# A change to a kernel

A Trainium2 kernel in raw Bass. Each change is traced through the code before it is run; then its result is given, and at the end why.

## The inputs

From the reference program:

~~~python
kernel_name = 'mk_xattn_ffn_d1_seqx_r4_4917d7'
~~~

The reference program's inputs, by name, type and shape:

~~~text
x: float32 [16, 256, 256]
ctx_768: float32 [16, 256, 192]
L0_xattn_w_q: float32 [256, 1024]
L0_xattn_w_k: float32 [192, 1024]
L0_xattn_w_v: float32 [192, 1024]
L0_xattn_w_o: float32 [1024, 256]
L0_xattn_b_o: float32 [256]
L0_ffn_router_w: float32 [256, 8]
L0_ffn_router_b: float32 [8]
L0_ffn_w1: float32 [8, 256, 1024]
L0_ffn_b1: float32 [8, 1024]
L0_ffn_w2: float32 [8, 1024, 256]
L0_ffn_b2: float32 [8, 256]
~~~

## The kernel

This version passes the check below. Parts that the changes do not touch are left out, as marked.

~~~python
from contextlib import ExitStack
import concourse.bass as bass
from concourse import mybir
F32 = mybir.dt.float32
F32R = mybir.dt.float32r
BF16 = mybir.dt.bfloat16
I32 = mybir.dt.int32
ALU = mybir.AluOpType
ACT = mybir.ActivationFunctionType
AX = mybir.AxisListType
P = 128
B, S, D = 16, 256, 256
CD = 192
HD = 64
INNER = 1024
PAIRS = INNER // P
ST = S // P
DC = D // P
NE, HID = 8, 1024
HC = HID // P
N = B * S
CAP = -(-N * 5 // (NE * 4))
ET = CAP // P
EPS = 1e-5
SCALE = HD ** -0.5
BIG = 65536.0
ID, GATE = D, D + 1
ROW = D + 1 + NE
HALF = CAP // 2
PERIODS = B * PAIRS // 2
PER_B = PAIRS // 2
UNITS = 4
XRING = 4
TURNS = -(-ET // 2)
TURN_AFTER = (3, 5, 7)
WSPLITS = 4
SPLITS = [(0, 0, 256), (1, 0, 256), (0, 256, 512), (1, 256, 512), (0, 512, 1024), (1, 512, 1024)]
VSPLITS = [(2, 0, 512), (2, 512, 1024), (3, 0, 512), (3, 512, 1024)]
assert CAP == ET * P and CAP % 2 == 0 and HALF <= 512
def timeline():
    def steps(names, n):
        return [(name, n) for name in names.split()]
    xt, q, k = "xt xt_hi xt_lo", "q q_hi q_lo", "k k_hi k_lo"
    half = ("inv0 norm0 norm1", "inv1 norm2 norm3")
# ... lines 45 to 125 left out
def w_piece(w, cut):
    n = w.shape[1] // (WSPLITS // 2)
    return w[:, cut * n:(cut + 1) * n, :]
TIMELINE = timeline()
WORK_BANKS = 3
TURN_BANK = (4, 0, 1, 4)
APART = {("x2t", B - 2): 2, ("logits", B - 2): 3, ("pos", B - 2): 4, ("logits", B - 1): 4}
GATHER = ((2, 3), (0, 1))
UP_BANK = (6, 2)
WORKS = [(s.removesuffix("_most"), n) for s, n in TIMELINE
         if s in ("xt", "q", "k", "v", "pv", "o_most", "x2t", "logits", "pos")
         or s == "o" and n < ST * (B - 1)]
WORKS = [w for w in WORKS if w not in APART]
WORK_READ = {"xt": "xt_lo", "q": "q_lo", "k": "k_lo", "v": "v_sb", "pv": "a_lo", "o": "x2", "x2t": "x2t_sb",
             "logits": "biased", "pos": "slots"}
def build(nc, x, ctxt, wq, wk, wv, wo, bo, rw, rb, w1, b1, w2, b2, out):
    es = ExitStack()
    with es:
        sems = {}
        def sem(name):
            if name not in sems:
                sems[name] = es.enter_context(nc.semaphore("s_" + name))
            return sems[name]
        def sb(stack, name, shape, dt=F32):
            return stack.enter_context(nc.sbuf_tensor(name, [P, *shape], dt))
        psum = es.enter_context(nc.psum_tensor("psum", [P, 8, 512], F32))
        table = nc.dram_tensor("slot_table", [NE * CAP, ROW], F32, kind="Internal").ap()
        ident = sb(es, "ident", [P])
# ... lines 154 to 207 left out
        before = sb(rest, "before", [NE], BF16)
# ... lines 209 to 212 left out
        late = es.enter_context(ExitStack())
        w1r, w2r = sb(late, "w1r", [DC, HID]), sb(late, "w2r", [HC, D])
        w1h, w1l, w2h, w2l = [], [], [], []
        for r in range(2):
            w1h.append(sb(late, f"w1h{r}", [DC, HID], F32R))
            w1l.append(sb(late, f"w1l{r}", [DC, HID], F32R))
            w2h.append(sb(late, f"w2h{r}", [HC, D], F32R))
            w2l.append(sb(late, f"w2l{r}", [HC, D], F32R))
        hidh, hidl = (sb(late, n, [HC, CAP], F32R) for n in ("hidh", "hidl"))
        hid = sb(late, "hid", [2, CAP])
        bufh, bufl = (sb(late, n, [2, DC, CAP], F32R) for n in ("bufh", "bufl"))
        rows = sb(late, "rows", [2, ET, ROW])
        rowi = sb(late, "rowi", [2, ET], I32)
        y = sb(late, "y", [2, ET, D])
        b2_all = sb(late, "b2_all", [NE, D])
        flat = lambda t: t.rearrange("p a b s -> p (a b s)") if len(t.shape) == 4 else t
        spread_hi = [xth[:, h, :, :] for h in range(2)]
        spread_lo = [xtl[:, h, :, :] for h in range(2)]
        onehot = [[flat(a[:, :, :, :])[:, 0:CAP] for a in pair] for pair in ((qh, ql), (kh, kl))]
        numbers_i, numbers = v[:, 0, 0, 0:CAP].bitcast(I32), v[:, 0, 1, 0:CAP]
        base_rows = prob[:, 0, :, :, :].rearrange("p u t s -> p (u t s)")[:, 0:ET * D]\
# ... lines 234 to 236 left out
        vraw = [flat(prob[:, 1, 0:2, :, :]), flat(v[:, 1, 1, :])]
        def piece(which, lo, hi, place):
            if which == 3:
                half, part = lo // 512, slice(lo // P, hi // P)
                return wo_raw[:, half, :, :], woh[:, part, :], wol[:, part, :]
            return (place.rearrange("p (k n) -> p k n", k=2), (wqh, wkh, wvh)[which][:, :, lo:hi],
                    (wql, wkl, wvl)[which][:, :, lo:hi])
        def pieces(at):
            return piece(*SPLITS[at], raw[at])
        def vpieces(at):
            return piece(*VSPLITS[at], vraw[at % 2])
        out_rows = out
        block = es.enter_context(nc.Block())
        def all_scattered(eng):
            for r in range(3):
                eng.wait_ge(sem(f"scatter{r}"), 16 * 2 * ST * ((B + 2 - r) // 3))
        def all_stored(eng):
            eng.wait_ge(sem("spare_clear"), 16)
            for r in range(2):
                eng.wait_ge(sem(f"x2_out{r}"), 16 * B // 2)
        def rows_ready(eng, e):
            if e == 0:
                eng.wait_ge(sem("rows_first"), 16)
            else:
                eng.wait_ge(sem(f"rows_in{e % 2}"), 16 * ((e + 1) // 2))
        @block.sync
        def _(sp):
            def load_x(b):
                if b >= XRING:
                    sp.wait_ge(sem("x2"), ST * (b - XRING + 1))
                sp.dma_start(xin[:, b % XRING, :, :], x[b].rearrange("(t p) d -> p t d", p=P))\
                  .then_inc(sem(f"x_in{b % XRING}"), 16)
            def load_ctx(b):
                if b >= 2:
                    sp.wait_ge(sem("ctx"), b - 1)
                cols = slice(b * S, (b + 1) * S)
                sp.dma_start(c0[:, b % 2, :], ctxt[0:P, cols]).then_inc(sem(f"ctx_in{b % 2}"), 16)
                for h in range(2):
                    sp.dma_start(c1[h * HD:(h + 1) * HD, b % 2, :], ctxt[P:CD, cols])\
                      .then_inc(sem(f"ctx_in{b % 2}"), 16)
            def load_piece(which, lo, hi, dst, done):
                w = (wq, wk, wv, wo)[which]
                if which == 0:
                    sp.dma_start(dst, w[:, lo:hi].rearrange("(k p) n -> p k n", p=P)).then_inc(sem(done), 16)
                elif which == 3:
                    sp.dma_start(dst, w[lo:hi, :].rearrange("(k p) n -> p k n", p=P)).then_inc(sem(done), 16)
                else:
                    sp.dma_start(dst[:, 0, :], w[0:P, lo:hi]).then_inc(sem(done), 16)
                    for h in range(2):
                        sp.dma_start(dst[h * HD:(h + 1) * HD, 1, :], w[P:CD, lo:hi]).then_inc(sem(done), 16)
            def load_split(at):
                load_piece(*SPLITS[at], pieces(at)[0], f"w_in{at}")
            def load_vsplit(at):
                load_piece(*VSPLITS[at], vpieces(at)[0], f"v_in{at}")
# ... lines 291 to 314 left out
            sp.dma_start(out_rows[N:N + CAP, :].rearrange("(s p) w -> p s w", p=P),
                         blank[:, :, 0:D]).then_inc(sem("spare_clear"), 16)
            def load_w(e):
                if e >= 1:
                    sp.wait_ge(sem("wsplit_hi"), WSPLITS * e)
                    sp.wait_ge(sem("wsplit_lo"), WSPLITS * e)
                sp.dma_start(w1r[:, :, :], w1[e].rearrange("(k p) n -> p k n", p=P)).then_inc(sem("w1_in"), 16)
                sp.dma_start(w2r[:, :, :], w2[e].rearrange("(k p) n -> p k n", p=P)).then_inc(sem("w2_in"), 16)
            def load_rows(e):
                if e == 0:
                    sp.dma_start(rows[:, 0, :, D:ROW], table[0:CAP, D:ROW].rearrange("(s p) w -> p s w", p=P))\
                      .then_inc(sem("rows_first"), 16)
                    return
                if e >= 2:
                    sp.wait_ge(sem("y"), ET * (e - 1))
                sp.dma_start(rows[:, e % 2, :, :],
                             table[e * CAP:(e + 1) * CAP, :].rearrange("(s p) w -> p s w", p=P))\
                  .then_inc(sem(f"rows_in{e % 2}"), 16)
            def load_base():
                for r in range(3):
                    sp.wait_ge(sem(f"scatter{r}"), 16 * 2 * ST * ((B - r) // 3))
                sp.wait_ge(sem("turn"), UNITS * (PERIODS - 1))
                sp.dma_start(base_rows, table[0:CAP, 0:D].rearrange("(s p) w -> p s w", p=P))\
                  .then_inc(sem("base_in"), 16)
            for b in range(B):
                if b + 3 < B:
                    load_ctx(b + 3)
# ... lines 342 to 358 left out
            for e in range(2, NE):
                load_w(e)
                if e + 1 < NE:
                    load_rows(e + 1)
            sp.wait_ge(sem("added"), 16 * ET * NE)
        @block.gpsimd
        def _(pool):
            done = [0]
            def link(ins):
                done[0] += 1
                ins.then_inc(sem("pool"), 1)
                pool.wait_ge(sem("pool"), done[0])
            def link_as(name, ins):
                ins.then_inc(sem(name), 1)
                told[name] = told.get(name, 0) + 1
                pool.wait_ge(sem(name), told[name])
# ... lines 375 to 405 left out
            def vsplit(w):
                pool.wait_ge(sem(f"v_in{w}"), 48 if VSPLITS[w][0] == 2 else 16)
                whole, head, rest_ = vpieces(w)
                link(pool.tensor_copy(head, whole))
                pool.tensor_tensor(rest_, whole, head.bitcast(F32), ALU.subtract).then_inc(sem("vsplit"), 1)
            def split_w(piece):
                part, cut = divmod(piece, WSPLITS // 2)
                pool.wait_ge(sem("wsplit_hi"), piece + 1)
                pool.tensor_tensor(w_piece((w1l, w2l)[part][0], cut), w_piece((w1r, w2r)[part], cut),
                                   w_piece((w1h, w2h)[part][0], cut).bitcast(F32), ALU.subtract)\
                    .then_inc(sem("wsplit_lo"), 1)
            def residual(b):
                pool.wait_ge(sem("const_in"), 48)
                pool.wait_ge(sem("ln1"), b + 1)
                for t in range(ST):
                    link_as("residual", pool.tensor_tensor(xin[:, b % XRING, t, :], xin[:, b % XRING, t, :],
                                                           bo_all[:, :], ALU.add))
# ... lines 423 to 438 left out
            def iota():
                pool.wait_ge(sem("pv"), PERIODS - PER_B)
                link(pool.iota(numbers_i, pattern=[[1, CAP]], base=1, channel_multiplier=0))
                link_as("iota", pool.tensor_copy(numbers, numbers_i))
            def row_lo(b):
                at = b - (B - 2)
                pool.wait_ge(sem("row_hi"), at + 1)
                link_as("row_lo", pool.tensor_tensor(spread_lo[at], row[:, b % 3, :, 0:D], spread_hi[at].bitcast(F32),
                                                     ALU.subtract))
# ... lines 448 to 488 left out
                pool.wait_ge(sem("rowi"), e + 1)
# ... lines 490 to 498 left out
        def _(pe):
            work = {w: n for n, w in enumerate(WORKS)}
            def bank(stage, n):
                if (stage, n) in APART:
                    pe.wait_ge(sem("exp"), UNITS * PERIODS)
                    pe.wait_ge(sem("probt"), UNITS * PERIODS - 1)
                    return psum[:, APART[stage, n], :]
                at = work[stage, n]
                if at >= WORK_BANKS:
                    s, m = WORKS[at - WORK_BANKS]
                    pe.wait_ge(sem(WORK_READ[s]), m + 1)
                return psum[:, 5 + at % WORK_BANKS, :]
            def products(dst, terms):
                for j, (lhs, rhs) in enumerate(terms):
                    mm = pe.matmul(dst, lhs, rhs, start=(j == 0), stop=(j == len(terms) - 1))
                return mm
            def warm(at):
                for j in range(at):
                    pe.transpose(psum[:, 4, j % 4 * P:(j % 4 + 1) * P], ident[:, :], ident[:, :])
            def xt(b):
                dst = bank("xt", b)
                pe.wait_ge(sem("ln1"), b + 1)
                for k in range(DC):
                    for t in range(ST):
                        mm = pe.transpose(dst[:, k * S + t * P:k * S + (t + 1) * P],
                                          xn[:, t, k * P:(k + 1) * P], ident[:, :])
                mm.then_inc(sem("xt"), 1)
            def q(n):
                b, dst = n // 4, bank("q", n)
                pe.wait_ge(sem("xt_lo"), b + 1)
                if n <= 2:
                    pe.wait_ge(sem("split_lo"), 2 * n + 1)
                for cc in range(2):
                    cols = slice((n % 4 * 2 + cc) * P, (n % 4 * 2 + cc + 1) * P)
                    mm = products(dst[:, cc * S:(cc + 1) * S],
                                  [(w[:, k, cols], a[:, b % 2, k, :]) for k in range(DC)
                                   for w, a in ((wqh, xth), (wqh, xtl), (wql, xth))])
                mm.then_inc(sem("q"), 1)
# ... lines 537 to 548 left out
            def v_(n):
                b, half, t = n // 4, n % 4 // 2, n % 2
                dst = bank("v", n)
                pe.wait_ge(sem("ctx"), b + 1)
                if n in (0, 2):
                    pe.wait_ge(sem("vsplit"), 1 if n == 0 else 2)
                cols, tt = slice(half * 512, half * 512 + 512), slice(t * P, (t + 1) * P)
                products(dst, [(c0h[:, b % 2, tt], wvh[:, 0, cols]), (c0l[:, b % 2, tt], wvh[:, 0, cols]),
                               (c0h[:, b % 2, tt], wvl[:, 0, cols]), (c1s[:, b % 2, tt], wvh[:, 1, cols]),
                               (c1s[:, b % 2, tt], wvl[:, 1, cols])]).then_inc(sem("v"), 1)
# ... lines 559 to 617 left out
            def o_most(n):
                o(n, range(PAIRS - 2))
            def o_(n):
                o(n, range(PAIRS - 2, PAIRS) if n >= ST * (B - 1) else range(PAIRS))
            def x2t_(b):
                dst = bank("x2t", b)
                pe.wait_ge(sem("ln2"), b + 1)
                for k in range(DC):
                    for t in range(ST):
                        mm = pe.transpose(dst[:, k * S + t * P:k * S + (t + 1) * P],
                                          row[:, b % 3, t, k * P:(k + 1) * P], ident[:, :])
                mm.then_inc(sem("x2t"), 1)
            def logits_of(dst, t):
                for k in range(DC):
                    for h in range(2):
                        r = slice(h * HD, (h + 1) * HD)
                        mm = pe.matmul(dst[r, t * NE:(t + 1) * NE], x2t[:, k, t * P + h * HD:t * P + (h + 1) * HD],
                                       rwt[:, k, :], start=(k == 0), stop=(k == DC - 1))
                return mm
            def logits(b):
                dst = bank("logits", b)
                pe.wait_ge(sem("x2t_sb"), b + 1)
                for t in range(ST):
                    mm = logits_of(dst, t)
                mm.then_inc(sem("logits"), 1)
            def x2t_part(n):
                b, t = divmod(n, ST)
                pe.wait_ge(sem("centered"), t + 1)
                pe.wait_ge(sem("probt"), UNITS * PERIODS - 1)
                for k in range(DC):
                    mm = pe.transpose(psum[:, t, k * P:(k + 1) * P], row[:, b % 3, t, k * P:(k + 1) * P], ident[:, :])
                mm.then_inc(sem("x2t_part"), 1)
            def logits_part(n):
                b, t = divmod(n, ST)
                dst = bank("logits", b) if t == 0 else psum[:, APART["logits", b], :]
                pe.wait_ge(sem("x2t_part_sb"), t + 1)
                pe.wait_ge(sem("slots"), b)
                mm = logits_of(dst, t)
                if t == ST - 1:
                    mm.then_inc(sem("logits"), 1)
# ... lines 658 to 683 left out
            def pos(b):
                dst = bank("pos", b)
                pe.wait_ge(sem("chosen"), b + 1)
                products(dst[:, 0:NE], [(upto[:, :], chosen[:, 0, :]), (ones[:, :], before[:, :])])
                products(dst[:, NE:2 * NE], [(upto[:, :], chosen[:, 1, :]), (ones[:, :], chosen[:, 0, :]),
                                             (ones[:, :], before[:, :])]).then_inc(sem("pos"), 1)
            pe.wait_ge(sem("ident"), 1)
            steps = dict(warm=warm, xt=xt, q=q, k=k, v=v_, scores=scores, pv=pv, o=o_, o_most=o_most, x2t=x2t_, logits=logits, pos=pos,
                         x2t_part=x2t_part, logits_part=logits_part, base=base, spread=spread,
                         turn0=lambda m: turn(m, 0), turn1=lambda m: turn(m, 1), turn2=lambda m: turn(m, 2),
                         turn3=lambda m: turn(m, 3))
            for stage, n in TIMELINE:
                if stage in steps:
                    steps[stage](n)
            def turn_rows(e, u):
                rows_ready(pe, e)
                at = TURNS * (e - 1) + u
                pe.wait_ge(sem("buf_lo"), max(2, at + 1))
                for s in range(2 * u, min(2 * u + 2, ET)):
                    for kk in range(DC):
                        col = (s - 2 * u) * D + kk * P
                        mm = pe.transpose(psum[:, at % 2, col:col + P],
                                          rows[:, e % 2, s, kk * P:(kk + 1) * P], ident[:, :])
                mm.then_inc(sem("turn_rows"), 1)
            def up(e):
                r = e % 2
                pe.wait_ge(sem("buf_lo"), 2 + TURNS * e if e else 1)
                pe.wait_ge(sem("wsplit_lo"), WSPLITS * e + WSPLITS // 2)
                for j in range(HC):
                    at = HC * e + j
                    if at >= 2:
                        pe.wait_ge(sem("gelu"), at - 1)
                    cols = slice(j * P, (j + 1) * P)
                    for half in range(2):
                        hs = slice(half * HALF, (half + 1) * HALF)
                        if at == 0 and half == 1:
                            pe.wait_ge(sem("buf_lo"), 2)
                        mm = products(psum[:, UP_BANK[at % 2] + half, 0:HALF],
                                      [(w[:, kk, cols], a[:, r, kk, hs]) for kk in range(DC)
                                       for w, a in ((w1h[r], bufh), (w1h[r], bufl), (w1l[r], bufh))])
                    mm.then_inc(sem("up"), 1)
                    if 1 <= e < NE - 1 and j in TURN_AFTER:
                        turn_rows(e + 1, TURN_AFTER.index(j))
            def down(e):
                r = e % 2
                pe.wait_ge(sem("wsplit_lo"), WSPLITS * (e + 1))
                for s in range(ET):
                    at = ET * e + s
                    if at >= 2:
                        pe.wait_ge(sem("y"), at - 1)
                    ss = slice(s * P, (s + 1) * P)
                    dst = psum[:, 4 + at % 2, 0:D]
                    for j in range(HC):
                        if s == 0:
                            pe.wait_ge(sem("hid_lo"), HC * e + j + 1)
                        for m, (a, w) in enumerate(((hidh, w2h[r]), (hidh, w2l[r]), (hidl, w2h[r]))):
                            mm = pe.matmul(dst, a[:, j, ss], w[:, j, :], start=(j == 0 and m == 0),
                                           stop=(j == HC - 1 and m == 2))
                    mm.then_inc(sem("down"), 1)
                    if e == 0 and s < TURNS:
                        turn_rows(1, s)
            for e in range(NE):
                up(e)
                down(e)
        @block.scalar
        def _(act):
            copy = lambda dst, src, **kw: act.activation(dst, src, ACT.Copy, **kw)
            def work_bank(stage, n):
                if (stage, n) in APART:
                    return psum[:, APART[stage, n], :]
                return psum[:, 5 + WORKS.index((stage, n)) % WORK_BANKS, :]
            def split(w):
                act.wait_ge(sem(f"w_in{w}"), 48 if SPLITS[w][0] in (1, 2) else 16)
                whole, head, _ = pieces(w)
                copy(head, whole).then_inc(sem("split_hi"), 1)
            def xt(b):
                act.wait_ge(sem("xt"), b + 1)
                if b >= 2:
                    act.wait_ge(sem("q"), 4 * (b - 1))
                copy(xth[:, b % 2, :, :], work_bank("xt", b).rearrange("p (k s) -> p k s", k=DC))\
                    .then_inc(sem("xt_hi"), 1)
            def q(n):
                act.wait_ge(sem("q"), n + 1)
                if n >= 2:
                    act.wait_ge(sem("scores"), 4 * (n - 1))
                copy(qh[:, n % 2, :, :], work_bank("q", n).rearrange("p (c s) -> p c s", c=2), scale=SCALE)\
                    .then_inc(sem("q_hi"), 1)
            def k(n):
                act.wait_ge(sem("k"), n + 1)
                if n >= 2:
                    act.wait_ge(sem("scores"), 4 * (n - 1))
                copy(kh[:, n % 2, :, :], work_bank("k", n).rearrange("p (c s) -> p c s", c=2))\
                    .then_inc(sem("k_hi"), 1)
            def v_(n):
                b, half, t = n // 4, n % 4 // 2, n % 2
                act.wait_ge(sem("v"), n + 1)
                if n <= 4:
                    act.wait_ge(sem("split_lo"), (1, 2, 3, 4, 6)[n])
                if n == 5:
                    act.wait_ge(sem("vsplit"), 2)
                if b >= 2:
                    act.wait_ge(sem("pv"), PER_B * (b - 1))
                copy(v[:, b % 2, t, half * 512:half * 512 + 512], work_bank("v", n)).then_inc(sem("v_sb"), 1)
            def exps(m, u):
                act.wait_ge(sem("max"), UNITS * m + u + 1)
                if m == 1 and u == 0:
                    act.wait_ge(sem("vsplit"), 1)
                if m >= 2:
                    act.wait_ge(sem("turn"), UNITS * (m - 2) + u + 1)
                for qb in range(ST):
                    last = act.activation(prob[:, m % 2, u, qb, :], psum[:, u, qb * S:(qb + 1) * S], ACT.Exp,
                                          bias=negmax[:, m % 2, u, qb:qb + 1],
                                          accum_out=total[:, m % 2, u, qb:qb + 1])
                last.then_inc(sem("exp"), 1)
            def turn(m, u):
                act.wait_ge(sem("turn"), UNITS * m + u + 1)
                if m == 1 and u == 0:
                    act.wait_ge(sem("split_lo"), 5)
                if m >= 2:
                    act.wait_ge(sem("pv"), m - 1)
                copy(probt[:, m % 2, u, :, :], psum[:, TURN_BANK[u], :].rearrange("p (k s) -> p k s", k=ST))\
                    .then_inc(sem("probt"), 1)
            def pv(m):
                b, c = divmod(2 * m, PAIRS)
                act.wait_ge(sem("pv"), m + 1)
                if m == PER_B:
                    act.wait_ge(sem("vsplit"), 4)
                if b >= 2:
                    act.wait_ge(sem("o"), ST * (b - 1))
                copy(ah[:, b % 2, c:c + 2, :], work_bank("pv", m).rearrange("p (c s) -> p c s", c=2))\
                    .then_inc(sem("a_hi"), 1)
            def x2t_(b):
                act.wait_ge(sem("x2t"), b + 1)
                if b >= 1:
                    act.wait_ge(sem("logits"), b)
                copy(x2t[:, :, :], work_bank("x2t", b).rearrange("p (k s) -> p k s", k=DC))\
                    .then_inc(sem("x2t_sb"), 1)
            def x2t_part(n):
                b, t = divmod(n, ST)
                act.wait_ge(sem("x2t_part"), t + 1)
                act.wait_ge(sem("logits"), b)
                copy(x2t[:, :, t * P:(t + 1) * P], psum[:, t, 0:DC * P].rearrange("p (k s) -> p k s", k=DC))                    .then_inc(sem("x2t_part_sb"), 1)
            def scale(b):
                act.wait_ge(sem("ln2_rstd"), b + 1)
                act.wait_ge(sem("x2t_part"), ST)
                for t in range(ST):
                    last = act.activation(row[:, b % 3, t, 0:D], row[:, b % 3, t, 0:D], ACT.Copy,
                                          scale=rstd["ln2"][:, t:t + 1])
                last.then_inc(sem("ln2"), 1)
            def row_hi(b):
                act.wait_ge(sem("ln2"), b + 1)
                act.wait_ge(sem("q"), PERIODS)
                copy(spread_hi[b - (B - 2)], row[:, b % 3, :, 0:D]).then_inc(sem("row_hi"), 1)
            def gate(b):
                act.wait_ge(sem("shifted"), b + 1)
                act.activation(lexp[:, :, :], lshift[:, :, :], ACT.Exp).then_inc(sem("gate_exp"), 1)
            def split_w(e, piece):
                r, part, cut = e % 2, *divmod(piece, WSPLITS // 2)
                if e == 0:
                    act.wait_ge(sem(("k", "v")[part]), (PERIODS, 4 * B)[part])
                act.wait_ge(sem(("w1_in", "w2_in")[part]), 16 * (e + 1))
                if e >= 2:
                    act.wait_ge(sem("down"), ET * (e - 1))
                if e == 1 and piece == 0:
                    act.wait_ge(sem("slots"), B)
                    all_scattered(act)
                    all_stored(act)
                copy(w_piece((w1h, w2h)[part][r], cut), w_piece((w1r, w2r)[part], cut))\
                    .then_inc(sem("wsplit_hi"), 1)
# ... lines 853 to 857 left out
                         copy2=lambda m: turn(m, 2), copy3=lambda m: turn(m, 3))
            for stage, n in TIMELINE:
                if stage in steps:
                    steps[stage](n)
            def gathered(half):
                act.wait_ge(sem("spread"), half + 1)
                for kk in range(DC):
                    last = copy(bufh[:, 0, kk, half * HALF:(half + 1) * HALF], psum[:, GATHER[half][kk], 0:HALF])
                last.then_inc(sem("buf_hi"), 1)
            def turn_rows(e, u):
                at, s0, s1 = TURNS * (e - 1) + u, 2 * u, min(2 * u + 2, ET)
                act.wait_ge(sem("turn_rows"), at + 1)
                if e >= 2:
                    act.wait_ge(sem("up"), HC * (e - 1))
                src = psum[:, at % 2, :].rearrange("p (s k c) -> p k s c", k=DC, c=P)
                for kk in range(DC):
                    last = copy(bufh[:, e % 2, kk, s0 * P:s1 * P].rearrange("p (s c) -> p s c", c=P),
                                src[:, kk, 0:s1 - s0, :])
                last.then_inc(sem("buf_hi"), 1)
            for half in range(2):
                gathered(half)
            act.wait_ge(sem("b1_in"), 16)
            for e in range(NE):
                for j in range(HC):
                    at = HC * e + j
                    act.wait_ge(sem("up"), at + 1)
                    if at >= 2:
                        act.wait_ge(sem("hid_lo"), at - 1)
                    act.activation(hid[:, at % 2, :].rearrange("p (a s) -> p a s", a=2),
                                   psum[:, UP_BANK[at % 2]:UP_BANK[at % 2] + 2, 0:HALF], ACT.Gelu,
                                   bias=b1t[:, e, j:j + 1]).then_inc(sem("gelu"), 1)
                    if 1 <= e < NE - 1 and j in TURN_AFTER:
                        turn_rows(e + 1, TURN_AFTER.index(j))
                if e + 1 < NE:
                    for piece in range(WSPLITS):
                        split_w(e + 1, piece)
                        if e == 0 and piece < TURNS:
                            turn_rows(1, piece)
        @block.vector
        def _(dve):
            done = [0]
            def link(ins):
                done[0] += 1
                ins.then_inc(sem("dve"), 1)
                dve.wait_ge(sem("dve"), done[0])
            def work_bank(stage, n):
                if (stage, n) in APART:
                    return psum[:, APART[stage, n], :]
                return psum[:, 5 + WORKS.index((stage, n)) % WORK_BANKS, :]
            def rest_of(dst, whole, head):
                return dve.tensor_tensor(dst, whole, head.bitcast(F32), ALU.subtract)
            def ln_stats(which, n, src):
                if n >= 1:
                    dve.wait_ge(sem(f"{which}_rstd"), n)
                for t in range(ST):
                    last = dve.bn_stats(stats[:, t, :], src(t))
                link(last)
                for t in range(ST):
                    last = dve.bn_aggr(mean_var[which][:, t, :], stats[:, t, :])
                last.then_inc(sem(f"{which}_var"), 1)
            def ln_apply(which, n, src, dst):
                dve.wait_ge(sem(f"{which}_rstd"), n + 1)
                for t in range(ST):
                    last = dve.tensor_scalar(dst(t), src(t), mean_var[which][:, t, 0:1], rstd[which][:, t:t + 1],
                                             ALU.subtract, ALU.mult)
                last.then_inc(sem(which), 1)
            def split(w):
                dve.wait_ge(sem("split_hi"), w + 1)
                whole, head, rest_ = pieces(w)
                rest_of(rest_, whole, head).then_inc(sem("split_lo"), 1)
            def ln1_stats(b):
                dve.wait_ge(sem(f"x_in{b % XRING}"), 16 * (b // XRING + 1))
                ln_stats("ln1", b, lambda t: xin[:, b % XRING, t, :])
            def ln1(b):
                if b >= 1:
                    dve.wait_ge(sem("xt"), b)
                ln_apply("ln1", b, lambda t: xin[:, b % XRING, t, :], lambda t: xn[:, t, :])
            def xt(b):
                dve.wait_ge(sem("xt_hi"), b + 1)
                rest_of(xtl[:, b % 2, :, :], work_bank("xt", b).rearrange("p (k s) -> p k s", k=DC),
                        xth[:, b % 2, :, :]).then_inc(sem("xt_lo"), 1)
            def q(n):
                dve.wait_ge(sem("q_hi"), n + 1)
                dve.scalar_tensor_tensor(ql[:, n % 2, :, :], work_bank("q", n).rearrange("p (c s) -> p c s", c=2),
                                         SCALE, qh[:, n % 2, :, :].bitcast(F32), ALU.mult, ALU.subtract)\
                   .then_inc(sem("q_lo"), 1)
            def k(n):
                dve.wait_ge(sem("k_hi"), n + 1)
                rest_of(kl[:, n % 2, :, :], work_bank("k", n).rearrange("p (c s) -> p c s", c=2),
                        kh[:, n % 2, :, :]).then_inc(sem("k_lo"), 1)
            def maxima(m, u):
                dve.wait_ge(sem("scores"), UNITS * m + u + 1)
                dve.tensor_reduce(negmax[:, m % 2, u, :], psum[:, u, :].rearrange("p (q s) -> p q s", q=ST),
                                  AX.X, ALU.max, negate=True).then_inc(sem("max"), 1)
            def inverse(m, half):
                dve.wait_ge(sem("exp"), UNITS * m + 2 * (half + 1))
                dve.reciprocal(invtot[:, m % 2, 2 * half:2 * half + 2, :], total[:, m % 2, 2 * half:2 * half + 2, :])\
                   .then_inc(sem("inv"), 1)
            def norm(m, u):
                dve.wait_ge(sem("inv"), 2 * m + u // 2 + 1)
                for qb in range(ST):
                    last = dve.tensor_scalar(prob[:, m % 2, u, qb, :], prob[:, m % 2, u, qb, :],
                                             invtot[:, m % 2, u, qb:qb + 1], None, ALU.mult)
                last.then_inc(sem("norm"), 1)
            def pv(m):
                b, c = divmod(2 * m, PAIRS)
                dve.wait_ge(sem("a_hi"), m + 1)
                if m == PER_B:
                    dve.wait_ge(sem("table_clear"), 16 * NE)
                    dve.wait_ge(sem("spare_clear"), 16)
                rest_of(al[:, b % 2, c:c + 2, :], work_bank("pv", m).rearrange("p (c s) -> p c s", c=2),
                        ah[:, b % 2, c:c + 2, :]).then_inc(sem("a_lo"), 1)
            def o(n):
                b, t = divmod(n, ST)
                dve.wait_ge(sem("o"), n + 1)
                if t == 0:
                    dve.wait_ge(sem("residual"), ST * (b + 1))
                    if b >= 2:
                        dve.wait_ge(sem(f"x2_out{b % 2}"), 16 * (b // 2))
                dve.tensor_tensor(x2[:, b % 2, t, :], work_bank("o", n)[:, 0:D], xin[:, b % XRING, t, :], ALU.add)\
                   .then_inc(sem("x2"), 1)
            def ln2_stats(b):
                dve.wait_ge(sem("x2"), ST * (b + 1))
                ln_stats("ln2", b, lambda t: x2[:, b % 2, t, :])
            def stat(n):
                b, t = divmod(n, ST)
                dve.wait_ge(sem("x2"), n + 1)
                dve.wait_ge(sem("ln2_rstd"), b)
                link(dve.bn_stats(stats[:, t, :], x2[:, b % 2, t, :]))
                dve.bn_aggr(mean_var["ln2"][:, t, :], stats[:, t, :]).then_inc(sem("stat"), 1)
            def center(n):
                b, t = divmod(n, ST)
                dve.wait_ge(sem("stat"), t + 1)
                dve.wait_ge(sem(f"scatter{b % 3}"), 16 * 2 * ST * (b // 3))
                dve.tensor_scalar(row[:, b % 3, t, 0:D], x2[:, b % 2, t, :], mean_var["ln2"][:, t, 0:1], None,
                                  ALU.subtract).then_inc(sem("centered"), 1)
            def ln2(b):
                if b >= 3:
                    dve.wait_ge(sem(f"scatter{b % 3}"), 16 * 2 * ST * (b // 3))
                ln_apply("ln2", b, lambda t: x2[:, b % 2, t, :], lambda t: row[:, b % 3, t, 0:D])
# ... lines 998 to 1012 left out
            def shift(b):
                dve.wait_ge(sem("biased"), b + 1)
                link(dve.tensor_reduce(lmax[:, :], logit[:, :, :], AX.X, ALU.max))
                dve.tensor_tensor(lshift[:, :, :], logit[:, :, :], lmax[:, :].unsqueeze(2).to_broadcast([P, ST, NE]),
                                  ALU.subtract).then_inc(sem("shifted"), 1)
            def gate(b):
                dve.wait_ge(sem("gate_exp"), b + 1)
                link(dve.tensor_reduce(lsum[:, :], lexp[:, :, :], AX.X, ALU.add))
                link(dve.reciprocal(linv[:, :], lsum[:, :]))
                dve.tensor_tensor(gates[:, :, :], lexp[:, :, :],
                                  linv[:, :].unsqueeze(2).to_broadcast([P, ST, NE]), ALU.mult)\
                   .then_inc(sem("gates"), 1)
            def compare(b):
                dve.wait_ge(sem("biased"), b + 1)
                shape = [P, ST, NE, NE]
                other = logit[:, :, :].unsqueeze(2).to_broadcast(shape)
                own = logit[:, :, :].unsqueeze(3).to_broadcast(shape)
                for t in range(ST):
                    dve.tensor_tensor(above[:, t], other[:, t], own[:, t], ALU.is_gt)
                    last = dve.tensor_tensor(equal[:, t], other[:, t], own[:, t], ALU.is_equal)
                last.then_inc(sem("compared"), 1)
            def rank_(b):
                shape = [P, ST, NE, NE]
                dve.wait_ge(sem("compared"), b + 1)
                link(dve.tensor_tensor(equal[:, :, :, :], equal[:, :, :, :],
                                       lower[:, :, :].unsqueeze(1).to_broadcast(shape), ALU.mult))
                link(dve.tensor_tensor(above[:, :, :, :], above[:, :, :, :], equal[:, :, :, :], ALU.add))
                link(dve.tensor_reduce(rank[:, :, :], above[:, :, :, :], AX.X, ALU.add))
                dve.tensor_scalar(chosen[:, :, :], rank[:, :, :], 2.0, None, ALU.is_lt).then_inc(sem("chosen"), 1)
            def slot_(b):
                dve.wait_ge(sem("pos"), b + 1)
                count = work_bank("pos", b)[:, 0:ST * NE].rearrange("p (t e) -> p t e", t=ST)
                dve.tensor_tensor(slot[:, :, :], count, slot0[:, :].unsqueeze(1).to_broadcast([P, ST, NE]), ALU.add)
                dve.scalar_tensor_tensor(valid[:, :, :], count, float(CAP), chosen[:, :, :], ALU.is_le, ALU.mult)\
                   .then_inc(sem("slots"), 1)
            def high(b):
                dve.wait_ge(sem("slots"), b + 1)
                dve.scalar_tensor_tensor(highkey[:, :, :], slot[:, :, :], 1.0, valid[:, :, :], ALU.add, ALU.mult)\
                   .then_inc(sem("high"), 1)
            def onehot_(b):
                at = b - (B - 2)
                dve.wait_ge(sem("high"), at + 1)
                dve.wait_ge(sem("scores"), UNITS * PERIODS)
                dve.wait_ge(sem("iota"), 1)
                for t in range(ST):
                    last = dve.tensor_scalar(onehot[at][t], numbers, highkey[:, t, 0:1], None, ALU.is_equal)
                last.then_inc(sem("onehot"), 1)
            def keys(b):
                dve.wait_ge(sem("slots"), b + 1)
# ... lines 1062 to 1067 left out
                if b < B - 2:
                    last = dve.scalar_tensor_tensor(highkey[:, :, :], slot[:, :, :], 1.0, valid[:, :, :], ALU.add,
                                                    ALU.mult)
                last.then_inc(sem("keys"), 1)
            def pick_(b):
                dve.wait_ge(sem("keys"), b + 1)
# ... lines 1074 to 1081 left out
                dve.tensor_copy(picki[:, b % 3, :, :], pick[:, :, :]).then_inc(sem("picks"), 1)
            def split_w(e, piece):
                r, part, cut = e % 2, *divmod(piece, WSPLITS // 2)
                dve.wait_ge(sem("wsplit_hi"), WSPLITS * e + piece + 1)
                rest_of(w_piece((w1l, w2l)[part][r], cut), w_piece((w1r, w2r)[part], cut),
                        w_piece((w1h, w2h)[part][r], cut)).then_inc(sem("wsplit_lo"), 1)
            steps = dict(split_lo=split, ln1=ln1, xt_lo=xt, w_rest=lambda piece: split_w(0, piece), q_lo=q, k_lo=k, max0=lambda m: maxima(m, 0), max1=lambda m: maxima(m, 1),
                         max2=lambda m: maxima(m, 2), max3=lambda m: maxima(m, 3), a_lo=pv, x2add=o,
# ... lines 1090 to 1094 left out
            for stage, n in TIMELINE:
                if stage in steps:
                    steps[stage](n)
            def gathered(half):
                dve.wait_ge(sem("buf_hi"), half + 1)
                for kk in range(DC):
                    part = lambda a: a[:, 0, kk, half * HALF:(half + 1) * HALF]
                    last = rest_of(part(bufl), psum[:, GATHER[half][kk], 0:HALF], part(bufh))
                last.then_inc(sem("buf_lo"), 1)
            def turn_rows(e, u):
                at, s0, s1 = TURNS * (e - 1) + u, 2 * u, min(2 * u + 2, ET)
                dve.wait_ge(sem("buf_hi"), 2 + at + 1)
                src = psum[:, at % 2, :].rearrange("p (s k c) -> p k s c", k=DC, c=P)
                for kk in range(DC):
                    part = lambda a: a[:, e % 2, kk, s0 * P:s1 * P].rearrange("p (s c) -> p s c", c=P)
                    last = rest_of(part(bufl), src[:, kk, 0:s1 - s0, :], part(bufh))
                last.then_inc(sem("buf_lo"), 1)
            def row_numbers(e):
                rows_ready(dve, e)
                if e >= 2:
                    dve.wait_ge(sem("added"), 16 * ET * (e - 1))
                dve.tensor_copy(rowi[:, e % 2, :], rows[:, e % 2, :, ID]).then_inc(sem("rowi"), 1)
            def split_hid(at):
                j = at % HC
                dve.wait_ge(sem("gelu"), at + 1)
                if j == 0 and at:
                    dve.wait_ge(sem("down"), ET * (at // HC))
                dve.tensor_copy(hidh[:, j, :], hid[:, at % 2, :]).then_inc(sem("hid_hi"), 1)
                dve.wait_ge(sem("hid_hi"), at + 1)
                rest_of(hidl[:, j, :], hid[:, at % 2, :], hidh[:, j, :]).then_inc(sem("hid_lo"), 1)
            def weigh(e, s):
                dve.wait_ge(sem("down"), ET * e + s + 1)
                if e >= 2 and s == 0:
                    dve.wait_ge(sem("added"), 16 * ET * (e - 1))
                link(dve.tensor_tensor(y[:, e % 2, s, :], psum[:, 4 + (ET * e + s) % 2, 0:D], b2_all[:, e, :], ALU.add))
                dve.tensor_scalar(y[:, e % 2, s, :], y[:, e % 2, s, :], rows[:, e % 2, s, GATE + e:GATE + e + 1],
                                  None, ALU.mult).then_inc(sem("y"), 1)
            for half in range(2):
                gathered(half)
            pick_(B - 1)
            for e in range(NE):
                for j in range(HC):
                    split_hid(HC * e + j)
                    if 1 <= e < NE - 1 and j in TURN_AFTER:
                        turn_rows(e + 1, TURN_AFTER.index(j))
                row_numbers(e)
                if e == 0:
                    dve.wait_ge(sem("b2_in"), 16)
                for s in range(ET):
                    if e + 1 < NE and s < WSPLITS:
                        split_w(e + 1, s)
                    weigh(e, s)
                    if e == 0 and s < TURNS:
                        turn_rows(1, s)
def kernel(x, ctx_768, L0_xattn_w_q, L0_xattn_w_k, L0_xattn_w_v, L0_xattn_w_o, L0_xattn_b_o,
           L0_ffn_router_w, L0_ffn_router_b, L0_ffn_w1, L0_ffn_b1, L0_ffn_w2, L0_ffn_b2):
    import numpy as np
    import concourse.bacc as bacc
    from concourse.bass_utils import run_bass_kernel_spmd as run
    ins = {
        "x": x,
        "ctxt": np.asarray(ctx_768).reshape(N, CD).T,
        "wq": L0_xattn_w_q, "wk": L0_xattn_w_k, "wv": L0_xattn_w_v, "wo": L0_xattn_w_o, "bo": L0_xattn_b_o,
        "rw": L0_ffn_router_w, "rb": L0_ffn_router_b, "w1": L0_ffn_w1,
        "b1": np.asarray(L0_ffn_b1).reshape(NE, HC, P).transpose(2, 0, 1),
        "w2": L0_ffn_w2, "b2": L0_ffn_b2,
    }
    nc = bacc.Bacc("TRN2", target_bir_lowering=False, num_devices=1)
    arrays, args = {}, []
    for name, a in ins.items():
        a = np.ascontiguousarray(a)
        arrays[f"in_{name}"] = a
        args.append(nc.dram_tensor(f"in_{name}", a.shape, F32, kind="ExternalInput").ap())
    args.append(nc.dram_tensor("out_rows", (N + CAP, D), F32, kind="ExternalOutput").ap())
    build(nc, *args)
    r = run(nc, [arrays], core_ids=[0])
    return r.results[0]["out_rows"][:N].reshape(B, S, D)
~~~

## The check

Each version is built for the chip and then run in the instruction-level simulator with its race detector on. The run must end, and the outputs must be finite and agree with the reference within bounds. A version can fail by a data race, a semaphore race, a deadlock, NaN or inf, wrong values, a read of memory that it has not written, or a refusal by the build. The simulator fills memory that was never written with NaN and refuses most reads of bytes that still belong to an earlier tile. The race detector takes semaphore waits and drains, with what follows from them, as order. Queue order serves between TensorE's matmuls and transposes, except in the row-tile case below; on another engine it does not order a compute instruction's write after an earlier compute instruction's read, whatever the distance. It also counts as data races, when nothing orders them, two engines on one PSUM bank and 32-partition quadrant, reads included; two matmuls from different row tiles of one tiling mode into one bank and quadrant; and two Pool instructions in which different Q7 cores both read or both write the same 16 partitions, the cores being counted from each operand's start partition. A wait on an engine's compute instruction covers its earlier compute instructions. Most reads of SBUF or PSUM bytes last written under another tensor's name are refused, padding included.

## Change 1, to the kernel above

~~~diff
--- before.py
+++ after.py
@@ -31,8 +31,11 @@
 PER_B = PAIRS // 2
 UNITS = 4
 XRING = 4
-TURNS = -(-ET // 2)
-TURN_AFTER = (3, 5, 7)
+SQ = 32
+GROUPS = P // SQ
+SQUARE_AFTER = (1, 2)
+HEAD_AFTER = (3, 4)
+REST_AFTER = (5, 6)
 WSPLITS = 4
 SPLITS = [(0, 0, 256), (1, 0, 256), (0, 256, 512), (1, 256, 512), (0, 512, 1024), (1, 512, 1024)]
 VSPLITS = [(2, 0, 512), (2, 512, 1024), (3, 0, 512), (3, 512, 1024)]
@@ -221,7 +224,9 @@
         hidh, hidl = (sb(late, n, [HC, CAP], F32R) for n in ("hidh", "hidl"))
         hid = sb(late, "hid", [2, CAP])
         bufh, bufl = (sb(late, n, [2, DC, CAP], F32R) for n in ("bufh", "bufl"))
-        rows = sb(late, "rows", [2, ET, ROW])
+        blocks = sb(late, "blocks", [DC, CAP // SQ, SQ])
+        turned = sb(late, "turned", [DC, CAP])
+        rows = sb(late, "rows", [2, ET, ROW - D])
         rowi = sb(late, "rowi", [2, ET], I32)
         y = sb(late, "y", [2, ET, D])
         b2_all = sb(late, "b2_all", [NE, D])
@@ -321,15 +326,21 @@
                 sp.dma_start(w1r[:, :, :], w1[e].rearrange("(k p) n -> p k n", p=P)).then_inc(sem("w1_in"), 16)
                 sp.dma_start(w2r[:, :, :], w2[e].rearrange("(k p) n -> p k n", p=P)).then_inc(sem("w2_in"), 16)
             def load_rows(e):
-                if e == 0:
-                    sp.dma_start(rows[:, 0, :, D:ROW], table[0:CAP, D:ROW].rearrange("(s p) w -> p s w", p=P))\
-                      .then_inc(sem("rows_first"), 16)
-                    return
+                done = "rows_first" if e == 0 else f"rows_in{e % 2}"
                 if e >= 2:
                     sp.wait_ge(sem("y"), ET * (e - 1))
                 sp.dma_start(rows[:, e % 2, :, :],
-                             table[e * CAP:(e + 1) * CAP, :].rearrange("(s p) w -> p s w", p=P))\
-                  .then_inc(sem(f"rows_in{e % 2}"), 16)
+                             table[e * CAP:(e + 1) * CAP, D:ROW].rearrange("(s p) w -> p s w", p=P))\
+                  .then_inc(sem(done), 16)
+                if e == 0:
+                    return
+                if e >= 2:
+                    sp.wait_ge(sem("turned"), DC * (e - 1))
+                squares = table[e * CAP:(e + 1) * CAP, 0:D].rearrange("(c i) (k g j) -> k g i c j", i=SQ, k=DC, g=GROUPS)
+                for k in range(DC):
+                    for g in range(GROUPS):
+                        sp.dma_start(blocks[g * SQ:(g + 1) * SQ, k, :, :], squares[k, g])\
+                          .then_inc(sem("blocks_in"), 16)
             def load_base():
                 for r in range(3):
                     sp.wait_ge(sem(f"scatter{r}"), 16 * 2 * ST * ((B - r) // 3))
@@ -695,19 +706,9 @@
             for stage, n in TIMELINE:
                 if stage in steps:
                     steps[stage](n)
-            def turn_rows(e, u):
-                rows_ready(pe, e)
-                at = TURNS * (e - 1) + u
-                pe.wait_ge(sem("buf_lo"), max(2, at + 1))
-                for s in range(2 * u, min(2 * u + 2, ET)):
-                    for kk in range(DC):
-                        col = (s - 2 * u) * D + kk * P
-                        mm = pe.transpose(psum[:, at % 2, col:col + P],
-                                          rows[:, e % 2, s, kk * P:(kk + 1) * P], ident[:, :])
-                mm.then_inc(sem("turn_rows"), 1)
             def up(e):
                 r = e % 2
-                pe.wait_ge(sem("buf_lo"), 2 + TURNS * e if e else 1)
+                pe.wait_ge(sem("buf_lo"), 2 + DC * e if e else 1)
                 pe.wait_ge(sem("wsplit_lo"), WSPLITS * e + WSPLITS // 2)
                 for j in range(HC):
                     at = HC * e + j
@@ -722,8 +723,6 @@
                                       [(w[:, kk, cols], a[:, r, kk, hs]) for kk in range(DC)
                                        for w, a in ((w1h[r], bufh), (w1h[r], bufl), (w1l[r], bufh))])
                     mm.then_inc(sem("up"), 1)
-                    if 1 <= e < NE - 1 and j in TURN_AFTER:
-                        turn_rows(e + 1, TURN_AFTER.index(j))
             def down(e):
                 r = e % 2
                 pe.wait_ge(sem("wsplit_lo"), WSPLITS * (e + 1))
@@ -740,8 +739,6 @@
                             mm = pe.matmul(dst, a[:, j, ss], w[:, j, :], start=(j == 0 and m == 0),
                                            stop=(j == HC - 1 and m == 2))
                     mm.then_inc(sem("down"), 1)
-                    if e == 0 and s < TURNS:
-                        turn_rows(1, s)
             for e in range(NE):
                 up(e)
                 down(e)
@@ -864,16 +861,11 @@
                 for kk in range(DC):
                     last = copy(bufh[:, 0, kk, half * HALF:(half + 1) * HALF], psum[:, GATHER[half][kk], 0:HALF])
                 last.then_inc(sem("buf_hi"), 1)
-            def turn_rows(e, u):
-                at, s0, s1 = TURNS * (e - 1) + u, 2 * u, min(2 * u + 2, ET)
-                act.wait_ge(sem("turn_rows"), at + 1)
+            def head_rows(e, k):
+                act.wait_ge(sem("turned"), DC * (e - 1) + k + 1)
                 if e >= 2:
                     act.wait_ge(sem("up"), HC * (e - 1))
-                src = psum[:, at % 2, :].rearrange("p (s k c) -> p k s c", k=DC, c=P)
-                for kk in range(DC):
-                    last = copy(bufh[:, e % 2, kk, s0 * P:s1 * P].rearrange("p (s c) -> p s c", c=P),
-                                src[:, kk, 0:s1 - s0, :])
-                last.then_inc(sem("buf_hi"), 1)
+                copy(bufh[:, e % 2, k, :], turned[:, k, :]).then_inc(sem("buf_hi"), 1)
             for half in range(2):
                 gathered(half)
             act.wait_ge(sem("b1_in"), 16)
@@ -886,13 +878,13 @@
                     act.activation(hid[:, at % 2, :].rearrange("p (a s) -> p a s", a=2),
                                    psum[:, UP_BANK[at % 2]:UP_BANK[at % 2] + 2, 0:HALF], ACT.Gelu,
                                    bias=b1t[:, e, j:j + 1]).then_inc(sem("gelu"), 1)
-                    if 1 <= e < NE - 1 and j in TURN_AFTER:
-                        turn_rows(e + 1, TURN_AFTER.index(j))
+                    if 1 <= e < NE - 1 and j in HEAD_AFTER:
+                        head_rows(e + 1, HEAD_AFTER.index(j))
                 if e + 1 < NE:
                     for piece in range(WSPLITS):
                         split_w(e + 1, piece)
-                        if e == 0 and piece < TURNS:
-                            turn_rows(1, piece)
+                        if e == 0 and 1 <= piece <= DC:
+                            head_rows(1, piece - 1)
         @block.vector
         def _(dve):
             done = [0]
@@ -1101,19 +1093,20 @@
                     part = lambda a: a[:, 0, kk, half * HALF:(half + 1) * HALF]
                     last = rest_of(part(bufl), psum[:, GATHER[half][kk], 0:HALF], part(bufh))
                 last.then_inc(sem("buf_lo"), 1)
-            def turn_rows(e, u):
-                at, s0, s1 = TURNS * (e - 1) + u, 2 * u, min(2 * u + 2, ET)
-                dve.wait_ge(sem("buf_hi"), 2 + at + 1)
-                src = psum[:, at % 2, :].rearrange("p (s k c) -> p k s c", k=DC, c=P)
-                for kk in range(DC):
-                    part = lambda a: a[:, e % 2, kk, s0 * P:s1 * P].rearrange("p (s c) -> p s c", c=P)
-                    last = rest_of(part(bufl), src[:, kk, 0:s1 - s0, :], part(bufh))
-                last.then_inc(sem("buf_lo"), 1)
+            def square_rows(e, k):
+                dve.wait_ge(sem("blocks_in"), 16 * GROUPS * (DC * (e - 1) + k + 1))
+                if e >= 2:
+                    dve.wait_ge(sem("buf_lo"), 2 + DC * (e - 1))
+                dve.transpose(turned[:, k, :], blocks[:, k, :, :].rearrange("p c j -> p (c j)"))\
+                   .then_inc(sem("turned"), 1)
+            def rest_rows(e, k):
+                dve.wait_ge(sem("buf_hi"), 2 + DC * (e - 1) + k + 1)
+                rest_of(bufl[:, e % 2, k, :], turned[:, k, :], bufh[:, e % 2, k, :]).then_inc(sem("buf_lo"), 1)
             def row_numbers(e):
                 rows_ready(dve, e)
                 if e >= 2:
                     dve.wait_ge(sem("added"), 16 * ET * (e - 1))
-                dve.tensor_copy(rowi[:, e % 2, :], rows[:, e % 2, :, ID]).then_inc(sem("rowi"), 1)
+                dve.tensor_copy(rowi[:, e % 2, :], rows[:, e % 2, :, ID - D]).then_inc(sem("rowi"), 1)
             def split_hid(at):
                 j = at % HC
                 dve.wait_ge(sem("gelu"), at + 1)
@@ -1127,7 +1120,7 @@
                 if e >= 2 and s == 0:
                     dve.wait_ge(sem("added"), 16 * ET * (e - 1))
                 link(dve.tensor_tensor(y[:, e % 2, s, :], psum[:, 4 + (ET * e + s) % 2, 0:D], b2_all[:, e, :], ALU.add))
-                dve.tensor_scalar(y[:, e % 2, s, :], y[:, e % 2, s, :], rows[:, e % 2, s, GATE + e:GATE + e + 1],
+                dve.tensor_scalar(y[:, e % 2, s, :], y[:, e % 2, s, :], rows[:, e % 2, s, GATE - D + e:GATE - D + e + 1],
                                   None, ALU.mult).then_inc(sem("y"), 1)
             for half in range(2):
                 gathered(half)
@@ -1135,8 +1128,10 @@
             for e in range(NE):
                 for j in range(HC):
                     split_hid(HC * e + j)
-                    if 1 <= e < NE - 1 and j in TURN_AFTER:
-                        turn_rows(e + 1, TURN_AFTER.index(j))
+                    if 1 <= e < NE - 1 and j in SQUARE_AFTER:
+                        square_rows(e + 1, SQUARE_AFTER.index(j))
+                    if 1 <= e < NE - 1 and j in REST_AFTER:
+                        rest_rows(e + 1, REST_AFTER.index(j))
                 row_numbers(e)
                 if e == 0:
                     dve.wait_ge(sem("b2_in"), 16)
@@ -1144,8 +1139,11 @@
                     if e + 1 < NE and s < WSPLITS:
                         split_w(e + 1, s)
                     weigh(e, s)
-                    if e == 0 and s < TURNS:
-                        turn_rows(1, s)
+                    if e == 0 and s == 1:
+                        for k in range(DC):
+                            square_rows(1, k)
+                    if e == 0 and 2 <= s < 2 + DC:
+                        rest_rows(1, s - 2)
 def kernel(x, ctx_768, L0_xattn_w_q, L0_xattn_w_k, L0_xattn_w_v, L0_xattn_w_o, L0_xattn_b_o,
            L0_ffn_router_w, L0_ffn_router_b, L0_ffn_w1, L0_ffn_b1, L0_ffn_w2, L0_ffn_b2):
     import numpy as np
~~~

### Trace

**Step 1. The hunks, in order.**
1. `TURNS` and `TURN_AFTER` go. `SQ=32`, `GROUPS=4`, `SQUARE_AFTER`, `HEAD_AFTER` and `REST_AFTER` arrive.
2. SBUF: `blocks [2,20,32]` and `turned [2,640]` are new. `rows` shrinks to `[2,5,9]`.
3. `load_rows`: the `rows` DMA carries columns D:ROW only. For e≥1 there are eight more DMAs into `blocks`, all on `blocks_in`, with a wait on `turned` for e≥2.
4. TensorE: `turn_rows` and its calls go. `up` waits `buf_lo` at 2+2e.
5. ScalarE: `head_rows` copies `turned` to `bufh`, with new call places.
6. VectorE: `square_rows` transposes `blocks` to `turned`, and `rest_rows` makes `bufl`.
7. `rows` indices are shifted by D.
8. VectorE call places: j=1,2 and j=5,6 for e in 1..6, and s=1,2,3 for e=0.

**Step 2. Constants and space.** N=4096, so CAP=640, ET=5, HALF=320, DC=2, ROW=265. The old `rows` took 2·5·265·4 = 10600 bytes a partition. The new ones take 5120 + 5120 + 360 = 10600. The total does not grow, so there is still space. The bytes now used by each name do move: the small `rows` sits where the tail of the old tensor was. What lay there earlier, and where `load_rows(0)` and `load_rows(1)` are issued, is in the left-out lines; that is not guessed at.

**Step 3. Is the 32×32 arrangement right?** `"(c i) (k g j) -> k g i c j"` with i=32, k=2, g=4 gives c=20, j=32. `squares[k, g]` is [32,20,32], as is `blocks[g*SQ:(g+1)*SQ, k, :, :]`. Partition 32g+i, column 32c+j holds table[32c+i, 128k+32g+j]. The Trainium skill (VectorE page) says the VectorE transpose turns each 32×32 block on its own. So `turned[32g+j, k, 32c+i]` = table[32c+i, 128k+32g+j], that is, feature 128k+p of slot s. This is what `bufh[:, r, kk, s]` needs. The partition is dim 0 of the destination, with c and j inside the row, so the SBUF addressing is legal. Both transpose operands are SBUF fp32 [128,640].

**Step 4. Shifted columns.** `ID - D` = 0 is the number column. `GATE - D + e` = 1+e reaches 8 at e=7, inside width 9. The DMA brings 9 columns for every e, and `rows_ready` still waits on `rows_first` for e=0 and on `rows_in{e%2}` otherwise. `rows` is overwritten for e after `y` ≥ 5(e−1), that is, after expert e−2's last `weigh`. `row_numbers(e-2)` is earlier on the same engine, so the wait covers it.

**Step 5. Reuse of `turned` and `bufh`.** `square_rows(e, k)` for e≥2 waits `buf_lo` ≥ 2+2(e−1). For e=2 that is 4, both `rest_rows(1, ·)`. Each of those had waited for its `buf_hi`, so ScalarE's read of `turned` is covered too. `head_rows(2, k)` waits `up` ≥ 8, so `up(0)` has finished with `bufh[:, 0]`; the `bufl` write follows through `buf_hi`. `up(7)` waits `buf_lo` ≥ 16 = 2+14, and experts 1..7 give 14 increments. These counts agree.

**Step 6. Can the queues wait on each other?** In e=0, ScalarE issues pieces 0 and 1, then `head_rows(1, 0)`, which needs `turned` 1. VectorE's s=0,1 need only `wsplit_hi` of pieces 0 and 1, then it issues both `square_rows`. At s=2 it needs piece 2, which ScalarE issues after that head. `rest_rows(1, 0)` then needs `buf_hi` 3, already issued. At s=3, piece 3 comes after `head_rows(1, 1)`, which needs `turned` 2, also given. In e=1, squares come after j=1,2, heads after j=3,4 and rests after j=5,6. On SP, `load_rows(3)` waits `y` ≥ 10 and `turned` ≥ 4; both come from work on experts 1 and 2 that needs nothing behind it. `load_w(3)` follows it. No cycle appears in the printed lines.

**Step 7. The removed TensorE block.** With it went waits on `rows_ready` and on `buf_lo` for banks 0 and 1. No new code writes those banks. `down` keeps bank 4+at%2, gated by `y`, and `up(1)` waits `buf_lo` ≥ 4. Nothing else leaned on the removed block.

**Step 8. Can the `blocks_in` waits be met by the wrong DMAs?** SP issues, for e=1, k=0 g=0..3 and then k=1 g=0..3, with no wait between any of them. Each ends in `.then_inc(sem("blocks_in"), 16)`, a total of 128. VectorE's first wait is `16 * GROUPS * (DC * (e - 1) + k + 1)`: for e=1, k=0 it is 64. Eight DMAs in flight on one semaphore can supply 64 in many ways, for example all 16 from three k=0 copies plus 16 from a k=1 copy. They can also supply part of each.

The 32-partition shape spreads each DMA over 16 SDMA engines, which finish independently. The Trainium skill (DMA page) says that two DMAs in flight sharing one semaphore let a wait for the earlier pass before it has landed, because the later one's engine completions fill the count. Same-queue issue is no completion order.

**Step 9. Does anything else close it?** The k=1 wait, 128, is the full total and is sound, but `square_rows(1, 0)` runs before it. For e=2 the k=0 wait is 192, with 128 settled and up to 128 more in flight; the same holds. For e=7 it is 16·4·13 = 832 out of 896. `sp.wait_ge(sem("turned"), DC * (e - 1))` separates experts only, not the two k groups. `rows_in` counts another DMA, and `square_rows` does not wait on it anyway. The other printed rings (`x_in`, `ctx_in`, `rows_in`) take separate semaphores for each slot in flight; `blocks_in` does not. So the transpose's read of `blocks[:, 0]` rests on a wait that different increments can meet.

**Step 10. Weighing.** Layout, indices, reuse and queue order hold on the printed lines. The shift of byte places in the late area stays a minor open point. The fault certain from the program's structure is the partial count on `blocks_in`, likely first at 64 of 128 for expert 1. The consequence is an unordered read of `blocks`, but the ambiguous wait is the first thing for a race detector to name. The forecast is a semaphore race.

Verdict before the run: it fails with a semaphore race (chance of passing: 7 in 100).

### Result

The version failed with a semaphore race.

~~~text
SemaphoreRace: DVE (I-17451) waits for semaphore $136 s_blocks_in >= 192, which can be met by SP (I-240) (incremented it to 144), SP (I-241) (incremented it to 160), SP (I-242) (incremented it to 176), SP (I-243) (incremented it to 192) and also by SP (I-244) (incremented it to 208), SP (I-245) (incremented it to 224), SP (I-246) (incremented it to 240), SP (I-247) (incremented it to 256): on hardware the wait may pass after either.
~~~

## Why change 1 failed

Another version passed the same check. Against the failing version:

~~~diff
--- before.py
+++ after.py
@@ -340,7 +340,7 @@
                 for k in range(DC):
                     for g in range(GROUPS):
                         sp.dma_start(blocks[g * SQ:(g + 1) * SQ, k, :, :], squares[k, g])\
-                          .then_inc(sem("blocks_in"), 16)
+                          .then_inc(sem(f"blocks_in{k}"), 16)
             def load_base():
                 for r in range(3):
                     sp.wait_ge(sem(f"scatter{r}"), 16 * 2 * ST * ((B - r) // 3))
@@ -1094,7 +1094,7 @@
                     last = rest_of(part(bufl), psum[:, GATHER[half][kk], 0:HALF], part(bufh))
                 last.then_inc(sem("buf_lo"), 1)
             def square_rows(e, k):
-                dve.wait_ge(sem("blocks_in"), 16 * GROUPS * (DC * (e - 1) + k + 1))
+                dve.wait_ge(sem(f"blocks_in{k}"), 16 * GROUPS * e)
                 if e >= 2:
                     dve.wait_ge(sem("buf_lo"), 2 + DC * (e - 1))
                 dve.transpose(turned[:, k, :], blocks[:, k, :, :].rearrange("p c j -> p (c j)"))\
~~~

`load_rows` issues eight DMAs per expert with no wait between them, four for k=0 and then four for k=1. All of them add 16 to `blocks_in`. `square_rows(2, 0)` waits for `16 * GROUPS * (DC * (e - 1) + k + 1)` = 64·3 = 192.

Expert 1's total of 128 is settled by then, since `sp.wait_ge(sem("turned"), DC * (e - 1))` waits for both earlier transposes. The next eight DMAs can bring 128 more. The message shows I-240 to I-243 taking the count to 192 and I-244 to I-247 taking it to 256. Because the DMAs are unordered, k=1 increments can fill the count while a k=0 copy is still in flight.

Rule, from the message and the Trainium skill's DMA page: a partial count over DMAs in flight on one semaphore does not say which have landed.

Both hunks are needed. `blocks_in{k}` gives each half its own count, and `16 * GROUPS * e` is then the full total issued on it. The next expert's DMAs on it come only after the `turned` wait. This cures the fault; it does not merely silence the check.

A chip could be harmed: by the DMA page, the engines finish independently, so `dve.transpose` could read expert 1's squares in `blocks[:, 0]`. Not run there.

The trace in hindsight. The forecast was right. Steps 8 and 9 decided it, and step 9's 192 with 128 settled is the message's case.

Step 10 says "first at 64 of 128 for expert 1"; the message names 192, expert 2's k=0 wait. The printed code also waits for 64 of 128 for expert 1, and why the checker did not name it is not shown.

Step 6 says `y` ≥ 10 and `turned` ≥ 4 "both come from work on experts 1 and 2"; `y` ≥ 10 is 5·2, experts 0 and 1. It also says s=0,1 "need only `wsplit_hi` of pieces 0 and 1"; `weigh` waits for `down` ≥ 1 and 2 as well. Neither makes a cycle.

The other version's pass settles, for the check, layout, queue order and the byte places left open in step 2.

To carry over. When a change splits one load into several DMAs on one semaphore and a consumer waits for part of them, check whether DMAs issued later, with no wait between, can supply that count. The wait is sound if every increment on that semaphore that it does not count is ordered after the wait or after the increments that it counts.
